# A change to a kernel

A Trainium2 kernel in Tile. Each change is traced through the code before it is run; then its result is given, and at the end why.

## The inputs

From the reference program:

~~~python
kernel_name = 'mk_conv_seq_d1_conv_nhwc256_79adce'
def setup_inputs(seed: int = 0):
    np.random.seed(seed)
    _w = jnp.asarray
    def _rec_inputs():
        import jax
        import jax.numpy as jnp
        _gk = jax.random.key(seed)
        x = -0.0002928 + 1 * jax.random.normal(jax.random.fold_in(_gk, 1), (4, 64, 64, 256), jnp.float32)
        return x
    x = _rec_inputs()
    def _L0_conv_setup():
        import jax, jax.numpy as jnp
        import numpy as np
        key = jax.random.key(seed)
        ks = jax.random.split(key, 8)
        B, W, H, C = (4, 64, 64, 256)
        C2 = C // 2
        s = 0.05
        x = jax.random.normal(ks[0], (B, W, H, C), dtype=jnp.float32)
        Wq = jax.random.normal(ks[1], (C, C2), dtype=jnp.float32) * s
        bq = jax.random.normal(ks[2], (C2,), dtype=jnp.float32) * s
        Wk = jax.random.normal(ks[3], (C, C2), dtype=jnp.float32) * s
        bk = jax.random.normal(ks[4], (C2,), dtype=jnp.float32) * s
        Wv = jax.random.normal(ks[5], (C, C), dtype=jnp.float32) * s
        bv = jax.random.normal(ks[6], (C,), dtype=jnp.float32) * s
        gamma = jnp.array([0.5], dtype=jnp.float32)
        return {'x': x, 'Wq': Wq, 'bq': bq, 'Wk': Wk, 'bk': bk, 'Wv': Wv, 'bv': bv, 'gamma': gamma}
    _L0_conv_all = _L0_conv_setup()
    _L0_conv_in = {k: v for k, v in _L0_conv_all.items() if k in ('Wq', 'bq', 'Wk', 'bk', 'Wv', 'bv', 'gamma', )}
    del _L0_conv_all
    return {
        "x": x,
        "L0_conv_Wq": _L0_conv_in["Wq"],
        "L0_conv_bq": _L0_conv_in["bq"],
        "L0_conv_Wk": _L0_conv_in["Wk"],
        "L0_conv_bk": _L0_conv_in["bk"],
        "L0_conv_Wv": _L0_conv_in["Wv"],
        "L0_conv_bv": _L0_conv_in["bv"],
        "L0_conv_gamma": _L0_conv_in["gamma"],
    }
~~~

## The kernel

This version passes the check below.

~~~python
from contextlib import ExitStack
from itertools import cycle
import concourse.bass as bass
import concourse.tile as tile
from concourse import mybir
from concourse.masks import make_identity
from concourse._compat import with_exitstack
F32 = mybir.dt.float32
F32R = mybir.dt.float32r
I32 = mybir.dt.int32
AF = mybir.ActivationFunctionType
ALU = mybir.AluOpType
AX = mybir.AxisListType
PSUM = bass.MemoryType.PSUM
DRAM = bass.MemoryType.DRAM
@with_exitstack
def kernel_body(
    ctx: ExitStack,
    tc: tile.TileContext,
    x: bass.AP,
    wq: bass.AP,
    bq: bass.AP,
    wk: bass.AP,
    bk: bass.AP,
    wv: bass.AP,
    bv: bass.AP,
    gamma: bass.AP,
    out: bass.AP,
):
    nc = tc.nc
    B, W, H, C = x.shape
    P = 128
    N = W * H
    C2 = C // 2
    NM = N // P
    KC = C // P
    NI = NM // 2
    Z_LOW, Z_HIGH = 2.0**-60, 2.0**80
    assert (C, C2, N, KC) == (256, P, 4096, 2)
    def columns(t, nb):
        return t.rearrange("b w h c -> b (w h c)").rearrange(
            "b (a s g f) -> b g a s f", a=P, s=2, f=nb
        )
    XB = 256
    xv = columns(x, XB)
    const = ctx.enter_context(tc.tile_pool(name="const", bufs=1))
    E = 2.0**-12
    UPPER = 1.0 - 2.0**-13
    REST = 1.0 / (1.0 + E)
    NB = 512
    NJ = NB // P
    NG = N // NB
    NU = NM // 2
    STEPS = NG * NU
    LOOK = 2
    xg, og = columns(x, NB), columns(out, NB)
    ident = const.tile([P, P], F32, name="ident")
    ones_r = const.tile([P, P], F32R, name="ones")
    ones = ones_r.bitcast(F32)
    again = const.tile([P, 1], I32, name="again")
    gam3 = const.tile([P, 3], F32, name="gam")
    gam, gam1, gam2 = (gam3[:, i : i + 1] for i in range(3))
    zs = const.tile([P, 1], F32, name="zs")
    rall = const.tile([P, B * NG, NJ], F32, name="rall")
    bias = const.tile([P, 2 * C2], F32, name="bias")
    bvs = const.tile([P, KC], F32, name="bvs")
    with ExitStack() as fast:
        fast.enter_context(tc.manual_schedule())
        pool = lambda name, bufs, **kw: fast.enter_context(
            tc.tile_pool(name=name, bufs=bufs, **kw)
        )
        qkv = pool("qkv", 1)
        ppool = pool("ppool", 2)
        work = pool("work", 2)
        kpool = pool("kpool", 3)
        dram = pool("dram", 2, space=DRAM)
        ps_e = pool("ps_e", 2, space=PSUM)
        ps_p = pool("ps_p", 1, space=PSUM)
        ps_o = pool("ps_o", 1, space=PSUM)
        vall = qkv.tile([P, NU, 2, 3, C], F32R, tag="v", name="v")
        wf = qkv.tile([P, 2, 3, KC, C], F32R, tag="wf", name="wf")
        zd = dram.tile([B * NG, P, NB], F32, tag="zd", name="zd", bufs=1)
        rd = dram.tile([B * NG, NB], F32, tag="rd", name="rd", bufs=1)
        xs4 = work.tile([P, 4, 2, XB], F32, tag="o", name="xs", bufs=1)
        raw = ppool.tile([P, 2, KC, C], F32, tag="x", name="raw")
        scaled = ppool.tile([P, 2, KC, C], F32, tag="x", name="scaled")
        nc.sync.dma_start(raw[:, 0, :, C2:], wk.rearrange("(k p) d -> p k d", p=P))
        nc.scalar.dma_start(raw[:, 0, :, :C2], wq.rearrange("(k p) d -> p k d", p=P))
        for s, engine in enumerate((nc.sync, nc.scalar)):
            engine.dma_start(xs4[:, 0, s], xv[0, 0][:, s])
        nc.sync.dma_start(raw[:, 1], wv.rearrange("(k p) e -> p k e", p=P))
        nc.gpsimd.memset(zs, 1.0)
        for eh in range(KC):
            nc.gpsimd.dma_start(bvs[:, eh : eh + 1], bv[eh * P : (eh + 1) * P].unsqueeze(1))
        rows = work.tile([P, XB], F32, tag="pf", name="rows")[:1]
        make_identity(nc, ident)
        nc.vector.tensor_scalar(ones_r, zs.to_broadcast([P, P]), 1.0, None, ALU.mult)
        nc.scalar.dma_start(rows[:, :C2], bq.unsqueeze(0))
        nc.scalar.dma_start(rows[:, C2:], bk.unsqueeze(0))
        nc.scalar.activation(zs, zs, AF.Exp)
        wp = ps_e.tile([P, P], F32, tag="e", name="wp")
        def warm(times):
            for _ in range(times):
                nc.tensor.matmul(wp, ones, ones, start=True, stop=True)
        warm(6)
        nc.gpsimd.dma_start(gam, gamma.partition_broadcast(P))
        qd, kf, vf, units, loads, now = {}, {}, {}, {}, {}, {}
        active, stores, xloads = [], [], []
        def proceed():
            for pieces in list(active):
                if next(pieces, StopIteration) is StopIteration:
                    active.remove(pieces)
        def split(h, l, d, y, two=False):
            nc.scalar.activation(h, y, AF.Identity, scale=UPPER * E)
            yield
            if two:
                nc.vector.scalar_tensor_tensor(
                    l, h.bitcast(F32), -1.0 / E, y, ALU.mult, ALU.add
                )
                nc.gpsimd.tensor_tensor(d, l.bitcast(F32), h.bitcast(F32), ALU.subtract)
                yield
                return
            for t, f in ((d, 1.0 / E + 1.0), (l, 1.0 / E)):
                nc.vector.scalar_tensor_tensor(t, h.bitcast(F32), -f, y, ALU.mult, ALU.add)
                yield
        def weights(w):
            y, c = scaled[:, w], E ** -(w + 1)
            engine = nc.gpsimd if w else nc.vector
            engine.tensor_scalar(y, raw[:, w], c, None, ALU.mult)
            h, l, d = (wf[:, w, f] for f in range(3))
            nc.scalar.activation(h, raw[:, w], AF.Identity, scale=UPPER * c)
            yield
            nc.vector.scalar_tensor_tensor(d, h.bitcast(F32), 1.0 + E, y, ALU.mult, ALU.subtract)
            yield
            nc.vector.tensor_tensor(l, y, h.bitcast(F32), ALU.subtract)
            yield
        def image(b):
            for g in range(NG):
                qd[b, g] = dram.tile([P, NJ, 3, P], F32, tag=f"qd{g}", name=f"qd_{b}_{g}")
            for t in range(NU):
                kf[b, t] = dram.tile([P, 2, 3, P], F32, tag=f"kf{t}", name=f"kf_{b}_{t}")
                vf[b, t] = dram.tile([P, 2, 3, C], F32, tag=f"vf{t}", name=f"vf_{b}_{t}")
        def bank(name, shape, b, ring):
            if b:
                tile_ = spare(name, shape)
                now["turn"] += 1
                return tile_
            pool, tag = next(rings[ring])
            return pool.tile(shape, F32, tag=tag, name=name)
        def spare(name, shape):
            pool, tag = now["banks"][now["turn"] % len(now["banks"])]
            return pool.tile(shape, F32, tag=tag, name=name)
        def x_pieces(t, b, i):
            pieces = xv[b, i].rearrange("(c j) s (k q i) -> q k j s c i", j=32, k=KC, q=4)
            for q in range(4):
                for k in range(KC):
                    to = t[q * 32 : (q + 1) * 32, k * XB : (k + 1) * XB]
                    yield to.rearrange("j (s c i) -> j s c i", s=2, c=4), pieces[q, k]
        BLOCKS = (8, 11, 14)
        def load_x(b, i):
            if b == B or i >= NI:
                return
            if b == 0:
                t = xs4[:, i % 4]
                if i in BLOCKS:
                    t = t.rearrange("p s f -> p (s f)")
                    for to, pieces in x_pieces(t, b, i):
                        nc.sync.dma_start(to, pieces)
                elif i:
                    nc.sync.dma_start(t, xv[b, i])
                loads["x", b, i] = t
                return
            pair = work.tile([P, 2, 2, XB], F32, tag="xd", name=f"x_{b}_{i}", bufs=1)
            for u in range(2):
                raw_x = pair[:, u].rearrange("p s f -> p (s f)")
                xloads.extend(x_pieces(raw_x, b, i + u))
                loads["x", b, i + u] = raw_x
        def transposed(b, i):
            xs = loads.pop(("x", b, i))
            tp = units["xt", b, i] = bank(f"xt_{b}_{i}", [P, KC, 2, P], b, 0)
            if b or i in BLOCKS:
                nc.vector.transpose(tp.rearrange("p k s a -> p (k s a)"), xs)
                return
            for k in range(KC):
                for s in range(2):
                    nc.tensor.transpose(tp[:, k, s, :], xs[:, s, k * P : (k + 1) * P], ident)
        def x_forms(b, i):
            y = units.pop(("xt", b, i))
            if b == 0:
                if i % 3 < 2:
                    f = ppool.tile([P, 3, KC, 2, P], F32R, tag="ld", name=f"xf_{b}_{i}")
                else:
                    f = work.tile([P, 4, KC, 2, P], F32R, tag="xf", name=f"xf_{b}_{i}", bufs=1)
                f = [f[:, j] for j in range(3)]
            else:
                if i % 2 == 0:
                    shape = [P, 2, KC, 2, 2, P]
                    f = work.tile(shape, F32R, tag="xf", name=f"xf_{b}_{i}", bufs=1)
                    d = work.tile([P, *shape[2:]], F32R, tag="xd", name=f"xd_{b}_{i}", bufs=1)
                    now["xf"] = [f[:, 0], f[:, 1], d]
                f = [y_[:, :, i % 2] for y_ in now["xf"]]
            units["xf", b, i] = f
            yield from split(*f, y, b == 0 and i > 1)
        def products(b, i, w, fs):
            xf = units["xf", b, i]
            if fs[0] == 2:
                ring = 1
                if b == 0 and w and i >= NI - 2:
                    ring = 0
                    next(rings[1])
                units[w, b, i] = bank(f"qv{w}_{b}_{i}", [P, 2, C], b, ring)
            to = units[w, b, i]
            for s in range(2):
                for f in fs:
                    for k in range(KC):
                        if w:
                            left, right = wf[:, 1, f, k, s * P : (s + 1) * P], xf[f][:, k]
                        else:
                            left, right = xf[f][:, k, s, :], wf[:, 0, f, k]
                        nc.tensor.matmul(
                            to[:, s, :],
                            left,
                            right.rearrange("p s a -> p (s a)") if w else right,
                            start=(f == 2 and s == k == 0),
                            stop=(f == 1 and k == KC - 1),
                            skip_group_check=True,
                        )
        def products_v(b, i, eh, fs):
            xf = now["xf"]
            if fs[0] == 2:
                units["v", b, i, eh] = bank(f"v{eh}_{b}_{i}", [P, 2, C], b, 1)
            to = units["v", b, i, eh]
            for f in fs:
                for k in range(KC):
                    nc.tensor.matmul(
                        to.rearrange("p u c -> p (u c)"),
                        wf[:, 1, f, k, eh * P : (eh + 1) * P],
                        xf[f][:, k].rearrange("p u s a -> p (u s a)"),
                        start=(f == 2 and k == 0),
                        stop=(f == 1 and k == KC - 1),
                        skip_group_check=True,
                    )
        def seed_qk(b, i):
            y = units[0, b, i]
            nc.vector.scalar_tensor_tensor(
                y, y, REST, bias.unsqueeze(1).to_broadcast([P, 2, C]), ALU.mult, ALU.add
            )
        def seed_v(i):
            y = units[1, 0, i]
            for eh in range(KC):
                nc.scalar.activation(
                    y[:, eh, :], y[:, eh, :], AF.Identity, bias=bvs[:, eh : eh + 1], scale=REST
                )
        def seed_v_pair(b, i, eh):
            y = units["v", b, i, eh]
            nc.scalar.activation(y, y, AF.Identity, bias=bvs[:, eh : eh + 1], scale=REST)
        def qk_forms(b, i):
            y = units.pop((0, b, i)).rearrange("p s (w a) -> p s w a", w=2)
            if b == 0 and i % 3 == 2:
                f = f3
            else:
                f = work.tile([P, 2, 2, 3, P], F32R, tag="pf", name=f"f_{b}_{i}")
            h = f[:, :, :, 0, :]
            nc.scalar.activation(h, y, AF.Identity, scale=UPPER / 64)
            yield
            for j, s, op in ((1, -64.0, ALU.add), (2, 64.0 * (1.0 + E), ALU.subtract)):
                nc.vector.scalar_tensor_tensor(
                    f[:, :, :, j, :], h.bitcast(F32), s, y, ALU.mult, op
                )
                yield
            for s in range(2):
                stores.append((kf[b, i // 2 + NU // 2 * s][:, i % 2], f[:, s, 1]))
                if b or s or i >= NJ:
                    stores.append((qd[b, i // NJ + NG // 2 * s][:, i % NJ], f[:, s, 0]))
                else:
                    stores.append((loads["q", 0, 0][:, i], f[:, s, 0]))
        def v_forms(i):
            y = units.pop((1, 0, i))
            units.pop(("xf", 0, i))
            yield from split(*(vall[:, i, :, f] for f in range(3)), y, i < NI - 2)
        def v_pair_forms(b, i, eh):
            y = units.pop(("v", b, i, eh))
            f = work.tile([P, 2, 3, C], F32R, tag="pf", name=f"vf{eh}_{b}_{i}")
            yield from split(*(f[:, :, j] for j in range(3)), y)
            for u in range(2):
                stores.append((vf[b, i + u][:, eh], f[:, u]))
        def store():
            for to, f in stores:
                if to.dtype == F32R:
                    nc.gpsimd.dma_start(to, f)
                else:
                    nc.sync.dma_start(to, f.bitcast(F32))
            stores.clear()
        def load_v(b, t, i):
            nc.gpsimd.dma_start(vall[:, t, i], vf[b, t][:, i])
        def q_tile(g, name, dtype=F32R):
            return work.tile([P, NJ, 3, P], dtype, tag=f"q{g % 2}", name=name, bufs=1)
        def load_q(b, g):
            loads["q", b, g] = q_tile(g, f"q_{b}_{g}")
            nc.gpsimd.dma_start(loads["q", b, g], qd[b, g])
        def load_k(n):
            b, u = divmod(n, STEPS)
            if b < B:
                t = kpool.tile([P, 2, 3, P], F32R, tag="k", name=f"k_{b}_{u}")
                nc.gpsimd.dma_start(t, kf[b, u % NU])
                loads["k", n] = t
        def forms(n, i, f):
            b, u = divmod(n, STEPS)
            return loads["k", n][:, i, f, :], loads["q", b, u // NU][:, :, f, :]
        def cross(n):
            if n >= B * STEPS:
                return
            for i in range(2):
                e = units["e", n, i] = ps_e.tile([P, NB], F32, tag="e", name=f"e_{n}_{i}")
                nc.tensor.matmul(e, *forms(n, i, 2), start=True, stop=False, skip_group_check=True)
                nc.scalar.mul(e, e, -REST)
        def energy(n):
            if n >= B * STEPS:
                return
            if n % NU:
                x = ppool.tile([P, 2, NB], F32, tag="x", name=f"x_{n}")
            else:
                x = ppool.tile([P, 2, NB], F32, tag="s", name=f"s_{n // NU}")
            units[n] = x
            for i in range(2):
                e = units.pop(("e", n, i))
                for f in range(2):
                    nc.tensor.matmul(
                        e, *forms(n, i, f), start=False, stop=(f == 1), skip_group_check=True
                    )
                nc.scalar.activation(x[:, i, :], e, AF.Exp, scale=(1.0 + E) ** 3 / E)
        def upper(n):
            if n >= B * STEPS:
                return
            h = ppool.tile([P, 2, NB], F32R, tag="h", name=f"h_{n}", bufs=3)
            nc.scalar.activation(h, units[n], AF.Identity, scale=UPPER)
            units[n] = units[n], h
        def halves(n):
            if n >= B * STEPS:
                return
            x, h = units[n]
            def summed():
                if n % NU:
                    s = now["s"]
                    nc.vector.tensor_tensor(s, s, x, ALU.add)
                else:
                    now["s"] = x
            def whole():
                s = now["sum"] = now["s"]
                nc.vector.tensor_tensor(s[:, 0, :], s[:, 0, :], s[:, 1, :], ALU.add)
            after = 0 < n < 5
            if not after:
                summed()
            if n % NU == NU - 1:
                whole()
            ld = ppool.tile([P, 2, 2, NB], F32R, tag="ld", name=f"ld_{n}")
            l, d = ld[:, 0], ld[:, 1]
            nc.vector.tensor_tensor(l, x, h.bitcast(F32), ALU.subtract)
            nc.vector.scalar_tensor_tensor(
                d, h.bitcast(F32), 1.0 + E, x, ALU.mult, ALU.subtract
            )
            if n == 2:
                next(vs)
                next(vs, None)
            if after:
                summed()
            units[n] = h, l, d
        def attend(n, j, order=(0, 1, 2)):
            t = n % NU
            if t == 0:
                for i, c in enumerate("ab"):
                    pool, tag = ps_o, f"{c}{j}"
                    if j and n >= (B - 1) * STEPS and n // NU % 2 == 0:
                        pool, tag = now["banks"][i]
                    now[c, j] = pool.tile([P, NB], F32, tag=tag, name=f"{c}{j}_{n // NU}")
            for f in order:
                to = now["ab"[f == 2], j]
                for i in (1, 0) if f == 1 else (0, 1):
                    nc.tensor.matmul(
                        to,
                        vall[:, t, i, f, j * P : (j + 1) * P],
                        units[n][f][:, i, :],
                        start=(t == 0 and i == 0 and f != 1),
                        stop=(t == NU - 1 and f != 0 and i == f // 2),
                        skip_group_check=True,
                    )
        def emptied(n, j, banks=None, only=None, vector=False):
            if j == 0:
                now["o"] = work.tile([P, 2, 2, NB], F32, tag="o", name=f"o_{n // NU}", bufs=1)
            for c, scale in enumerate((gam2, gam1)):
                if only in (None, c):
                    y = banks[c] if banks else now["ab"[c], j]
                    to = now["o"][:, c, j, :]
                    if vector:
                        nc.vector.tensor_scalar(to, y, scale, None, ALU.mult)
                    else:
                        nc.scalar.activation(to, y, AF.Identity, scale=scale)
        def finish(n, o, s):
            b, g = divmod(n, NG)
            r4 = rall[:, n, :]
            nc.sync.dma_start(zd[n], s[:, 0, :])
            yield
            y = q_tile(n, f"y_{n}", F32).rearrange("p j f a -> p (j f) a")
            for j in range(NJ):
                nc.sync.dma_start(
                    y[j * 32 : (j + 1) * 32, :NJ],
                    zd[n].rearrange("(a p) (j c) -> j p a c", p=32, j=NJ)[j],
                )
            for _ in range(3):
                yield
            nc.gpsimd.dma_start(o[:, 0], o[:, 1], accum_op=ALU.add)
            for _ in range(3):
                yield
            nc.vector.tensor_reduce(
                y[:, 4].rearrange("p (f c) -> p c f", f=NJ),
                y[:, :NJ].rearrange("p a (c f) -> p c f a", f=NJ),
                AX.X,
                ALU.add,
            )
            nc.vector.transpose(y[:, 5], y[:, 4])
            nc.vector.tensor_reduce(r4, y[:, 5].rearrange("p (f c) -> p f c", f=NJ), AX.X, ALU.add)
            nc.vector.reciprocal(r4, r4)
            nc.sync.dma_start(rd[n, :].rearrange("(p j) -> p j", j=NJ), r4)
            yield
            r = o[:, 1, 0]
            nc.sync.dma_start(r, rd[n, :].partition_broadcast(P))
            yield
            yield
            nc.vector.tensor_tensor(
                o[:, 0], o[:, 0], r.unsqueeze(1).to_broadcast([P, 2, NB]), ALU.mult
            )
            yield
            nc.gpsimd.dma_start(o[:, 0], xg[b, g], accum_op=ALU.add)
            for _ in range(3):
                yield
            nc.sync.dma_start(og[b, g], o[:, 0])
        def inside(ok, r):
            nc.vector.tensor_scalar(ok, r, 1.0 / Z_HIGH, None, ALU.is_ge)
            nc.vector.scalar_tensor_tensor(ok, r, 1.0 / Z_LOW, ok, ALU.is_le, ALU.mult)
        def finish_last(n, xr):
            b, g = B - 1, NG - 1
            S = now["sum"][:, 0, :]
            zp = ps_e.tile([P, NJ, 2], F32, tag="e", name="zp")
            for j in range(NJ):
                nc.tensor.matmul(
                    zp[:, j, :], S[:, j * P : (j + 1) * P], ones[:, :2], start=True, stop=True
                )
            attend(n, 0)
            r4 = rall[:, B * NG - 1, :]
            nc.vector.reciprocal(r4, zp[:, :, 0])
            o = work.tile([P, 2, NB], F32, tag="o", name="o_last", bufs=1)
            y0, y1 = o[:, 0, :], o[:, 1, :]
            nc.scalar.activation(y0, now["a", 0], AF.Identity, scale=gam2)
            ok = ppool.tile([P, 2, NB], F32, tag="x", name="last")[:, 0, : B * NG * NJ]
            inside(ok, rall.rearrange("p n j -> p (n j)"))
            nc.vector.tensor_reduce(zs, ok, AX.X, ALU.min)
            rp = ps_e.tile([P, NB], F32, tag="e", name="rp")
            for j in range(NJ):
                nc.tensor.matmul(
                    rp[:, j * P : (j + 1) * P],
                    r4[:, j : j + 1].to_broadcast([P, P]),
                    ident,
                    start=True,
                    stop=True,
                )
            np_ = ps_p.tile([P, 1], F32, tag="p0", name="np")
            nc.tensor.matmul(np_, ones, zs, start=True, stop=True)
            attend(n, 1, (2, 0, 1))
            nc.scalar.activation(y1, now["b", 1], AF.Identity, scale=gam1)
            nc.vector.scalar_tensor_tensor(y0, now["b", 0], gam1, y0, ALU.mult, ALU.add)
            nc.vector.tensor_scalar(again, np_, P - 0.5, None, ALU.is_lt)
            nc.vector.tensor_tensor(y0, y0, rp, ALU.mult)
            nc.vector.tensor_tensor(xr[:, 0, :], xr[:, 0, :], y0, ALU.add)
            nc.sync.dma_start(og[b, g][:, 0], xr[:, 0, :])
            nc.vector.scalar_tensor_tensor(y1, now["a", 1], gam2, y1, ALU.mult, ALU.add)
            nc.vector.tensor_tensor(y1, y1, rp, ALU.mult)
            nc.vector.tensor_tensor(xr[:, 1, :], xr[:, 1, :], y1, ALU.add)
            nc.sync.dma_start(og[b, g][:, 1], xr[:, 1, :])
        R = 2 * STEPS // NI
        def step(n, engine):
            if n < 0:
                return
            b, u = divmod(n, STEPS)
            i, r = divmod(u, R)
            b, i = b + 1, 2 * i
            if b >= B:
                return
            made = now["made"]
            def begin(key, pieces):
                made[key] = pieces
                next(pieces)
            if engine == "pe":
                if r == 5:
                    products(b, i, 0, (2,))
                    products(b, i + 1, 0, (2,))
                elif r == 6:
                    products(b, i, 0, (0, 1))
                    products(b, i + 1, 0, (0, 1))
                elif r in (9, 11):
                    products_v(b, i, r // 11, (2,))
                elif r in (10, 12):
                    products_v(b, i, r // 12, (0, 1))
            elif engine == "act":
                if r in (3, 4):
                    begin(("x", r - 3), x_forms(b, i + r - 3))
                elif r in (7, 8):
                    begin(("qk", r - 7), qk_forms(b, i + r - 7))
                elif r in (10, 12):
                    seed_v_pair(b, i, r // 12)
                    if r == 12:
                        load_x(b + (i + 2) // NI, (i + 2) % NI)
                elif r in (11, 13):
                    begin(("v", r // 13), v_pair_forms(b, i, r // 13))
            else:
                if r in (1, 2):
                    transposed(b, i + r - 1)
                elif r in (3, 4):
                    next(made["x", r - 3])
                    next(made["x", r - 3])
                elif r == 5:
                    seed_qk(b, i)
                    seed_qk(b, i + 1)
                elif 7 <= r <= 10:
                    next(made["qk", (r - 7) // 2])
                    if r % 2 == 0:
                        next(made["qk", (r - 7) // 2], None)
                elif 11 <= r <= 14:
                    next(made["v", (r - 11) // 2])
                    if r % 2 == 0:
                        next(made["v", (r - 11) // 2], None)
        now["made"] = {}
        now["turn"], now["banks"] = 0, [(ps_p, "p0"), (ps_p, "p1")]
        rings = cycle(now["banks"]), cycle([(ps_o, tag) for tag in ("a0", "b0", "a1", "b1")])
        image(0)
        loads["q", 0, 0] = q_tile(0, "q_0_0")
        f3 = q_tile(1, "f3").rearrange("p (s w) f a -> p s w f a", s=2)
        for i in range(4):
            load_x(0, i)
        transposed(0, 0)
        warm(2)
        w0, w1, x0 = weights(0), weights(1), x_forms(0, 0)
        for _ in range(3):
            next(w0)
        for _ in range(3):
            next(x0)
        bb = ps_e.tile([P, C], F32, tag="e", name="bb")
        nc.tensor.matmul(bb, ones[:1], rows, start=True, stop=True)
        nc.scalar.activation(bias, bb, AF.Identity, scale=REST)
        next(w1)
        nc.gpsimd.tensor_scalar(bvs, bvs, REST / E, None, ALU.mult)
        products(0, 0, 0, (2,))
        seed_qk(0, 0)
        transposed(0, 1)
        warm(1)
        load_x(0, 4)
        x1 = x_forms(0, 1)
        next(x1)
        next(w1)
        next(x1)
        next(w1)
        next(x1)
        nc.gpsimd.tensor_scalar(gam1, gam, 1.0 + E, None, ALU.mult)
        nc.gpsimd.tensor_scalar(gam2, gam1, 1.0 + E, None, ALU.mult)
        for i in range(NI):
            products(0, i, 0, (0, 1))
            qk = qk_forms(0, i)
            next(qk)
            if i == 0:
                products(0, 0, 1, (2,))
                seed_v(0)
                transposed(0, 2)
                load_x(0, 5)
                x2 = x_forms(0, 2)
                next(x2)
                next(x2)
            if i + 1 < NI:
                products(0, i + 1, 0, (2,))
                seed_qk(0, i + 1)
            next(qk)
            next(qk)
            next(qk, None)
            if i == NI - 1:
                next(vs)
                next(vs, None)
            products(0, i, 1, (0, 1))
            vs = v_forms(i)
            next(vs)
            if i < NI - 2:
                next(vs)
                next(vs, None)
            if i + 1 < NI:
                products(0, i + 1, 1, (2,))
                seed_v(i + 1)
            if i + 3 < NI:
                transposed(0, i + 3)
                for _ in x_forms(0, i + 3):
                    pass
            load_x(0, i + 6)
            store()
            if i in (7, 10):
                cross(i // 9)
            elif i in (8, 11):
                energy(i // 9)
            elif i in (9, 12):
                upper(i // 10)
            elif i == 14:
                halves(0)
            if i in (3, 6, 9):
                load_k(i // 3 - 1)
            elif i in (11, 13):
                load_k(i // 2 - 2)
        for n in range(B * STEPS):
            b, u = divmod(n, STEPS)
            g, t = divmod(u, NU)
            final = n == B * STEPS - 1
            if n == 0:
                image(1)
                load_x(1, 0)
            if u == STEPS - 5 and b + 2 < B:
                image(b + 2)
            if n == B * STEPS - 6:
                xr = ppool.tile([P, 2, NB], F32, tag="s", name="xr")
                nc.sync.dma_start(xr, xg[b, g])
            cross(n + LOOK)
            turn = t == NU - 1 and not final
            if t == 0 and n:
                upper(n + LOOK - 1)
            p = n - 2 + (n > 17)
            step(p, "act")
            late = n >= (B - 1) * STEPS
            if not final:
                attend(n, 0)
            if late and 1 <= t <= 2 and n > 1:
                emptied(n - 1 - t, 1, done, t - 1)
            energy(n + LOOK)
            load_k(n + LOOK + 3)
            store()
            if t == 0 and n:
                done = full
            if turn:
                emptied(n, 0)
            else:
                upper(n + LOOK)
            step(p, "pe")
            if turn:
                active.append(finish(n // NU, now["o"], now["s"]))
            if t == 0 and n and not late:
                emptied(n - 1, 1, done, vector=True)
            halves(n + 1)
            step(p, "dve")
            if final:
                finish_last(n, xr)
                break
            attend(n, 1)
            full = now["a", 1], now["b", 1]
            if n == 17:
                for engine in ("act", "pe", "dve"):
                    step(p + 1, engine)
            if t == 8 and n + NU < B * STEPS:
                load_q(*divmod(n // NU + 1, NG))
            for m in range(2 * NU):
                c, r = divmod(n + NU - 3 - 13 * m // 16, STEPS)
                if r == 0 and 0 < c < B:
                    load_v(c, m // 2, m % 2)
            proceed()
            for to, pieces in xloads[:6]:
                nc.sync.dma_start(to, pieces)
            del xloads[:6]
    NB = 512
    NG = N // NB
    NJ = NB // P
    NP = NM // 2
    with tc.If(nc.values_load(again[0:1, 0:1]) > 0), ExitStack() as general:
        pool = lambda name, bufs, **kw: general.enter_context(
            tc.tile_pool(name=name, bufs=bufs, **kw)
        )
        xpool, xtpool, qkv = pool("gx", 2), pool("gxt", 2), pool("gqkv", 1)
        ppool, work = pool("gp", NP + 2), pool("gw", 1)
        wqk_sb = qkv.tile([P, KC, 2 * C2], F32, tag="wqk", name="wqk_sb")
        nc.sync.dma_start(wqk_sb[:, :, :C2], wq.rearrange("(k p) d -> p k d", p=P))
        nc.sync.dma_start(wqk_sb[:, :, C2:], wk.rearrange("(k p) d -> p k d", p=P))
        wv_sb = qkv.tile([P, KC, C], F32, tag="wv", name="wv_sb")
        nc.sync.dma_start(wv_sb, wv.rearrange("(k p) e -> p k e", p=P))
        bqk_sb = qkv.tile([P, 2 * C2], F32, tag="bqk", name="bqk_sb")
        nc.gpsimd.dma_start(bqk_sb[:, :C2], bq.partition_broadcast(P))
        nc.gpsimd.dma_start(bqk_sb[:, C2:], bk.partition_broadcast(P))
        bv_sb = qkv.tile([P, KC], F32, tag="bv", name="bv_sb")
        for eh in range(KC):
            nc.gpsimd.dma_start(bv_sb[:, eh : eh + 1], bv[eh * P : (eh + 1) * P].unsqueeze(1))
        ps_s = pool("gs", 2, space=PSUM)
        ps_t = pool("gt", 2, space=PSUM)
        ps_o = pool("go", 1, space=PSUM)
        class Projection:
            def __init__(self, b, xpool, psum, xt_out, qk_out, v_out):
                self.b, self.xpool, self.psum = b, xpool, psum
                self.xt_out, self.qk_out, self.v_out = xt_out, qk_out, v_out
                self.xs, self.xt = {}, {}
            def load(self, g):
                if g < NI and g not in self.xs:
                    self.xs[g] = self.xpool.tile([P, 2, XB], F32, tag="x", name=f"x_{self.b}_{g}")
                    nc.sync.dma_start(self.xs[g], xv[self.b, g])
            def transposed(self, i):
                for g in range(i, i + 2):
                    self.load(g)
                pool, tag = self.psum()
                tp = pool.tile([P, KC, 2, P], F32, tag=tag, name=f"xt_{self.b}_{i}")
                for k in range(KC):
                    for s in range(2):
                        nc.tensor.transpose(
                            tp[:, k, s, :],
                            self.xs[i][:, s, k * P : (k + 1) * P],
                            ident,
                        )
                self.xt[i] = self.xt_out(i)
                nc.scalar.copy(self.xt[i], tp)
            def qk(self, i):
                pool, tag = self.psum()
                qk = pool.tile([P, 2, 2 * C2], F32, tag=tag, name=f"qk_{self.b}_{i}")
                for s in range(2):
                    for k in range(KC):
                        nc.tensor.matmul(
                            qk[:, s, :],
                            self.xt[i][:, k, s, :],
                            wqk_sb[:, k, :],
                            start=(k == 0),
                            stop=(k == KC - 1),
                        )
                for dst, o in self.qk_out(i):
                    w = dst.shape[2]
                    nc.vector.tensor_tensor(
                        dst,
                        qk[:, :, o : o + w],
                        bqk_sb[:, o : o + w].unsqueeze(1).to_broadcast([P, 2, w]),
                        ALU.add,
                    )
            def v(self, i):
                pool, tag = self.psum()
                vp = pool.tile([P, KC, C], F32, tag=tag, name=f"v_{self.b}_{i}")
                for eh in range(KC):
                    for k in range(KC):
                        nc.tensor.matmul(
                            vp[:, eh, :],
                            wv_sb[:, k, eh * P : (eh + 1) * P],
                            self.xt[i][:, k].rearrange("p s a -> p (s a)"),
                            start=(k == 0),
                            stop=(k == KC - 1),
                        )
                to, bias, scale = self.v_out(i)
                for eh in range(KC):
                    nc.scalar.activation(
                        to[:, eh, :],
                        vp[:, eh, :],
                        AF.Identity,
                        bias=bias[:, eh : eh + 1],
                        scale=scale,
                    )
        for b in range(B):
            pvT = qkv.tile([P, NM, C], F32, tag="pvT", name=f"gpvT_{b}")
            pq = qkv.tile([P, NM, P], F32, tag="pq", name=f"gpq_{b}")
            pk = qkv.tile([P, NM, P], F32, tag="pk", name=f"gpk_{b}")
            pqf = pq.rearrange("p j d -> p (j d)")
            pr = Projection(
                b,
                xpool,
                lambda: (ps_t, "t"),
                lambda i: xtpool.tile([P, KC, 2, P], F32, tag="xt", name=f"gxt_{b}_{i}"),
                lambda i: ((pq[:, i::NI, :], 0), (pk[:, i::NI, :], C2)),
                lambda i: (pvT[:, 2 * i : 2 * i + 2, :], bv_sb, 1.0),
            )
            for i in range(NI):
                pr.transposed(i)
                pr.qk(i)
                pr.v(i)
            for g in range(NG):
                ps = []
                mx = work.tile([P, 2, NB], F32, tag="mx", name=f"gmx_{b}_{g}")
                for t in range(NP):
                    sp = ps_s.tile([P, 2, NB], F32, tag="s", name=f"gs_{b}_{g}_{t}")
                    for h in range(2):
                        nc.tensor.matmul(
                            sp[:, h, :],
                            pk[:, 2 * t + h, :],
                            pqf[:, g * NB : (g + 1) * NB],
                            start=True,
                            stop=True,
                        )
                    p = ppool.tile([P, 2, NB], F32, tag="p", name=f"gp_{b}_{g}_{t}")
                    nc.scalar.copy(p, sp)
                    ps.append(p)
                    nc.vector.tensor_tensor(mx, mx if t else p, p, ALU.max)
                m1 = work.tile([P, NB], F32, tag="m1", name=f"gm1_{b}_{g}")
                nc.vector.tensor_tensor(m1, mx[:, 0, :], mx[:, 1, :], ALU.max)
                tp = ps_t.tile([P, NJ, P], F32, tag="t", name=f"gmt_{b}_{g}")
                for j in range(NJ):
                    nc.tensor.transpose(tp[:, j, :], m1[:, j * P : (j + 1) * P], ident)
                cm = work.tile([P, NJ], F32, tag="cm", name=f"gcm_{b}_{g}")
                nc.vector.tensor_reduce(cm, tp, AX.X, ALU.max)
                diag = work.tile([P, NJ, P], F32, tag="diag", name=f"gdiag_{b}_{g}")
                nc.vector.tensor_tensor(
                    diag,
                    ident.unsqueeze(1).to_broadcast([P, NJ, P]),
                    cm.unsqueeze(2).to_broadcast([P, NJ, P]),
                    ALU.mult,
                )
                sb = ps_t.tile([P, NB], F32, tag="t", name=f"gsb_{b}_{g}")
                nc.tensor.matmul(
                    sb, ones, diag.rearrange("p j n -> p (j n)"), start=True, stop=True
                )
                shift = work.tile([P, NB], F32, tag="shift", name=f"gshift_{b}_{g}")
                nc.vector.tensor_copy(shift, sb)
                ssum = work.tile([P, 2, NB], F32, tag="ssum", name=f"gssum_{b}_{g}")
                acc = [
                    ps_o.tile([P, NB], F32, tag=f"o{s}", name=f"go{s}_{b}_{g}")
                    for s in range(2)
                ]
                for t, p in enumerate(ps):
                    nc.vector.tensor_tensor(
                        p, p, shift.unsqueeze(1).to_broadcast([P, 2, NB]), ALU.subtract
                    )
                    nc.scalar.activation(p, p, AF.Exp)
                    if t == 0:
                        nc.vector.tensor_copy(ssum, p)
                    else:
                        nc.vector.tensor_tensor(ssum, ssum, p, ALU.add)
                    for h in range(2):
                        for s in range(2):
                            nc.tensor.matmul(
                                acc[s],
                                pvT[:, 2 * t + h, s * P : (s + 1) * P],
                                p[:, h, :],
                                start=(t == h == 0),
                                stop=(2 * t + h == NM - 1),
                            )
                xr = xpool.tile([P, 2, NB], F32, tag="xr", name=f"gxr_{b}_{g}")
                nc.sync.dma_start(xr, xg[b, g])
                nc.vector.tensor_tensor(ssum[:, 0, :], ssum[:, 0, :], ssum[:, 1, :], ALU.add)
                zb = ps_t.tile([P, NB], F32, tag="t", name=f"gzb_{b}_{g}")
                nc.tensor.matmul(zb, ones, ssum[:, 0, :], start=True, stop=True)
                r = work.tile([P, NB], F32, tag="r", name=f"gr_{b}_{g}")
                nc.vector.reciprocal(r, zb)
                for s in range(2):
                    y = work.tile([P, NB], F32, tag="y", name=f"gy_{b}_{g}_{s}")
                    nc.vector.scalar_tensor_tensor(y, r, gam, acc[s], ALU.mult, ALU.mult)
                    nc.vector.tensor_tensor(xr[:, s, :], xr[:, s, :], y, ALU.add)
                nc.sync.dma_start(og[b, g], xr)
_INS = [
    "x", "L0_conv_Wq", "L0_conv_bq", "L0_conv_Wk", "L0_conv_bk",
    "L0_conv_Wv", "L0_conv_bv", "L0_conv_gamma",
]
_OUT = (4, 64, 64, 256)
def kernel(**inputs):
    import numpy as _np
    import concourse.bacc as _bacc
    from concourse.bass_utils import run_bass_kernel_spmd as _run
    nc = _bacc.Bacc("TRN2", target_bir_lowering=False, num_devices=1)
    arrays, args = {}, []
    for name in _INS:
        a = _np.ascontiguousarray(inputs[name])
        arrays[f"in_{name}_dram"] = a
        args.append(
            nc.dram_tensor(
                f"in_{name}_dram", a.shape, mybir.dt.from_np(a.dtype), kind="ExternalInput"
            ).ap()
        )
    args.append(nc.dram_tensor("out_0_dram", _OUT, F32, kind="ExternalOutput").ap())
    with tile.TileContext(nc) as tc:
        kernel_body(tc, *args)
    r = _run(nc, [arrays], core_ids=[0])
    return r.results[0]["out_0_dram"]
~~~

## The check

Each version is built for the chip and then run in the instruction-level simulator with its race detector on. The run must end, and the outputs must be finite and agree with the reference within bounds. A version can fail by a data race, a semaphore race, a deadlock, NaN or inf, wrong values, a read of memory that it has not written, or a refusal by the build. The simulator fills memory that was never written with NaN and refuses most reads of bytes that still belong to an earlier tile. Tile gives a tile its slot at its first write; tiles of one tag take their slots in the order in which the code first writes them, while other ready work may be reordered; a deadlock over slots is found when the kernel is built.

## Change 1, to the kernel above

~~~diff
--- before.py
+++ after.py
@@ -103,9 +103,10 @@
             for _ in range(times):
                 nc.tensor.matmul(wp, ones, ones, start=True, stop=True)
         warm(6)
+        nc.tensor.matmul(wp[:, :64], ones, ones[:, :64], start=True, stop=True)
         nc.gpsimd.dma_start(gam, gamma.partition_broadcast(P))
         qd, kf, vf, units, loads, now = {}, {}, {}, {}, {}, {}
-        active, stores, xloads = [], [], []
+        active, stores, xloads, later = [], [], [], []
         def proceed():
             for pieces in list(active):
                 if next(pieces, StopIteration) is StopIteration:
@@ -156,16 +157,18 @@
                 for k in range(KC):
                     to = t[q * 32 : (q + 1) * 32, k * XB : (k + 1) * XB]
                     yield to.rearrange("j (s c i) -> j s c i", s=2, c=4), pieces[q, k]
-        BLOCKS = (8, 11, 14)
+        def issue(pieces):
+            for to, piece in xloads[:pieces]:
+                nc.sync.dma_start(to, piece)
+            del xloads[:pieces]
+        BLOCKS = (12, 15)
         def load_x(b, i):
             if b == B or i >= NI:
                 return
             if b == 0:
                 t = xs4[:, i % 4]
                 if i in BLOCKS:
-                    t = t.rearrange("p s f -> p (s f)")
-                    for to, pieces in x_pieces(t, b, i):
-                        nc.sync.dma_start(to, pieces)
+                    t = apart[:, BLOCKS.index(i)]
                 elif i:
                     nc.sync.dma_start(t, xv[b, i])
                 loads["x", b, i] = t
@@ -277,7 +280,7 @@
         def v_forms(i):
             y = units.pop((1, 0, i))
             units.pop(("xf", 0, i))
-            yield from split(*(vall[:, i, :, f] for f in range(3)), y, i < NI - 2)
+            yield from split(*(vall[:, i, :, f] for f in range(3)), y, True)
         def v_pair_forms(b, i, eh):
             y = units.pop(("v", b, i, eh))
             f = work.tile([P, 2, 3, C], F32R, tag="pf", name=f"vf{eh}_{b}_{i}")
@@ -359,9 +362,9 @@
             nc.vector.scalar_tensor_tensor(
                 d, h.bitcast(F32), 1.0 + E, x, ALU.mult, ALU.subtract
             )
-            if n == 2:
-                next(vs)
-                next(vs, None)
+            if n in (1, 2):
+                next(later[n - 1])
+                next(later[n - 1], None)
             if after:
                 summed()
             units[n] = h, l, d
@@ -536,6 +539,9 @@
         f3 = q_tile(1, "f3").rearrange("p (s w) f a -> p s w f a", s=2)
         for i in range(4):
             load_x(0, i)
+        apart = work.tile([P, 2, 2 * XB], F32, tag="xd", name="apart", bufs=1)
+        for u, i in enumerate(BLOCKS):
+            xloads.extend(x_pieces(apart[:, u], 0, i))
         transposed(0, 0)
         warm(2)
         w0, w1, x0 = weights(0), weights(1), x_forms(0, 0)
@@ -570,32 +576,36 @@
                 seed_v(0)
                 transposed(0, 2)
                 load_x(0, 5)
+                issue(2)
                 x2 = x_forms(0, 2)
                 next(x2)
                 next(x2)
             if i + 1 < NI:
                 products(0, i + 1, 0, (2,))
+                if i + 3 in BLOCKS:
+                    transposed(0, i + 3)
                 seed_qk(0, i + 1)
             next(qk)
             next(qk)
             next(qk, None)
-            if i == NI - 1:
-                next(vs)
-                next(vs, None)
             products(0, i, 1, (0, 1))
             vs = v_forms(i)
             next(vs)
             if i < NI - 2:
                 next(vs)
                 next(vs, None)
+            else:
+                later.append(vs)
             if i + 1 < NI:
                 products(0, i + 1, 1, (2,))
                 seed_v(i + 1)
             if i + 3 < NI:
-                transposed(0, i + 3)
+                if i + 3 not in BLOCKS:
+                    transposed(0, i + 3)
                 for _ in x_forms(0, i + 3):
                     pass
             load_x(0, i + 6)
+            issue({0: 4, 9: 2, 10: 2}.get(i, i < 5))
             store()
             if i in (7, 10):
                 cross(i // 9)
@@ -625,7 +635,7 @@
             turn = t == NU - 1 and not final
             if t == 0 and n:
                 upper(n + LOOK - 1)
-            p = n - 2 + (n > 17)
+            p = n - 3 + 2 * (n > 17)
             step(p, "act")
             late = n >= (B - 1) * STEPS
             if not final:
@@ -656,6 +666,7 @@
             if n == 17:
                 for engine in ("act", "pe", "dve"):
                     step(p + 1, engine)
+                    step(p + 2, engine)
             if t == 8 and n + NU < B * STEPS:
                 load_q(*divmod(n // NU + 1, NG))
             for m in range(2 * NU):
@@ -663,9 +674,7 @@
                 if r == 0 and 0 < c < B:
                     load_v(c, m // 2, m % 2)
             proceed()
-            for to, pieces in xloads[:6]:
-                nc.sync.dma_start(to, pieces)
-            del xloads[:6]
+            issue(6)
     NB = 512
     NG = N // NB
     NJ = NB // P
~~~

### Trace

1. The hunks in order.
- One 64-column matmul is added into `wp` (tag `e`), and a list `later` is added.
- `issue(pieces)` is new. `BLOCKS` goes from (8, 11, 14) to (12, 15), and those units read `apart[:, index]` instead of `xs4`.
- `v_forms` always passes two=True.
- `halves` finishes `later[n-1]` for n of 1 and 2.
- `apart`, tag `xd`, is [P, 2, 512] F32. `xloads` gets the pieces of units 12 and 15.
- In the image 0 loop there is `issue(2)`, an earlier `transposed` for blocks, deferred v forms for units 14 and 15, and `issue({0: 4, 9: 2, 10: 2}.get(i, i < 5))`.
- `p` becomes `n - 3 + 2 * (n > 17)`, with an added `step(p + 2, engine)` at n = 17.
- The closing load loop becomes `issue(6)`.

2. Added matmul: the output is `wp[:, :64]`, 256 bytes inside one bank. Its operands are `ones` and `ones[:, :64]`, both written by the `ones_r` instruction. It has start=True and sits behind `warm(6)` on the same engine. MATMULs start and complete in program order per the Trainium skill's TensorE page, "Matmul & The Clock Gate". Closed.

3. Space of tag `xd`: `apart` is 2 x 512 x 4 = 4096 bytes per partition. The pair [2, 2, 256] is 4096 and the `d` tile [2, 2, 2, 128] is 4096. The slot does not grow. The new name is bound before any `load_x(0, 12)`, which is first called at i = 6, so there is no name error.

4. Does the step shift break the production of image 1? STEPS = 8 * 16 = 128 and R = 16. n = 3 gives p = 0, and n = 17 gives p = 14 plus steps 15 and 16. n = 18 gives p = 17, and n = 19 gives 18. No step is skipped or repeated. Step 15 (r = 15) and step 16 (r = 0) match no branch. From n = 18 on, p = n - 1, the same as the old n - 2 + 1. The first `transposed(1, 0)` is at p = 1, n = 4. Closed.

5. Deferred v forms: at i = 14 and i = 15 `next(vs)` issues only `h`, and the generator goes to `later`. Units (1, 0, 14) and (1, 0, 15) take ring 0, that is p0 and p1, because `i >= NI - 2`. `halves(1)` runs at n = 0 and finishes `later[0]`; `halves(2)` runs at n = 1 and finishes `later[1]`. Could another tile take p0 or p1 sooner? The first image 1 tile there is xt at n = 4, after both reads. `attend` first reads `vall[:, 14]` at n = 14. With two=True, GpSimd reads `l` and `h`, both in SBUF, so no PSUM operand reaches it. Closed.

6. Early transposes: at i = 9, `transposed(0, 12)` takes a ring 0 bank after `products(0, 10, 0, (2,))`. xt 11 was already consumed by `x_forms(0, 11)` at i = 8. The later `x_forms(0, 12)` finds `units["xt", 0, 12]`. At i = 12 the same holds for unit 15. `loads["x", 0, 12]` is set at i = 6 and `loads["x", 0, 15]` at i = 9. The keys exist. Units 8, 11 and 14 now go through `xs4` with a plain load and PE transposes, and the two layouts agree with their consumers. The keys say nothing about the bytes, however.

7. Who writes `apart`? Only the entries of `xloads`, through `issue`. `x_pieces` loops q over 4 and k over KC = 2, so it yields 8 pieces per unit. Entries 0 to 7 are unit 12 and entries 8 to 15 are unit 15, 16 in all. Are they all issued before their reader?
- i = 0: `issue(2)`, then `issue(4)`: 6 issued.
- i = 1, 2, 3, 4: `get` returns `i < 5`, True, and a slice by True takes one entry: 7, 8, 9, 10.
- i = 5 to 8: False, slice `[:0]`, nothing: 10.
- i = 9: 2 entries: 12.
- i = 10: 2 entries: 14.
- i = 11: False: 14.
- i = 12: the transpose comes before the `issue` of its own trip, which is also False.

Unit 12 has its 8 pieces by the end of i = 2 and is read at i = 9, so it is complete. Unit 15 is read at i = 12 with only entries 8 to 13 issued, six of eight.

8. Which bytes are missing? Entries 14 and 15 are q = 3 with k = 0 and 1: `t[96:128, 0:256]` and `t[96:128, 256:512]` of `apart[:, 1]`. That is every byte of partitions 96 to 127 for that unit. `transposed(0, 15)` issues `nc.vector.transpose(tp.rearrange("p k s a -> p (k s a)"), xs)` over all 128 partitions and 512 columns.

9. Might another line write them first? `load_x(0, 15)` takes the BLOCKS arm, which only binds `t` and issues no DMA. The other `issue` call, `issue(6)`, is in the n loop, after the whole image 0 loop. There the two leftover entries go out at n = 0 at the head of the list, long after the reader. No earlier `xd` tile exists: `apart` is the tag's first tile, and the image 1 pair and `d` come later. So those bytes hold no data at i = 12. No dependency can repair this, since tracking follows program order and the writer comes later in it.

10. Leftover effect at n = 0: the two writes to `apart` precede the first writes of the image 1 pair in the list. The list then holds 18 entries and drains in three calls of 6, n = 0 to 2, before n = 4. Image 1 itself is not harmed.

11. Weighing: the matmul, the tag, the step shift, the deferred forms and the banks close. The piece count does not: 14 of 16 entries are issued before `transposed(0, 15)`, on every schedule. The forecast is that the Vector transpose reads 32 partitions of `apart[:, 1]` that nothing has written, met during image 0. NaN further on would be a consequence of that read, so the unwritten read ranks first.

Verdict before the run: it reads memory that it has not written, or goes out of bounds (chance of passing: 3 in 100).

### Result

The version read memory that it had not written, or went out of bounds.

~~~text
RuntimeError: Attempt to read data for sbuf tensor apart_169 (id: 22) accessed memory that's partially uninitialized
~~~

## Trying a fix

Steps 7 to 9 already found this fault: the message's partially uninitialized `apart_169` is `apart`, whose entries 14 and 15 are missing at `transposed(0, 15)`. The repair must issue two more entries before trip 12; extending the one-piece trips through 5 and 6 supplies both.

~~~diff
--- before.py
+++ after.py
@@ -606,5 +606,5 @@
                     pass
             load_x(0, i + 6)
-            issue({0: 4, 9: 2, 10: 2}.get(i, i < 5))
+            issue({0: 4, 9: 2, 10: 2}.get(i, i < 7))
             store()
             if i in (7, 10):
~~~

Issued entries become 6 at trip 0, 12 after trip 6, 14 after trip 9 and 16 after trip 10, so both units are complete before their transposes at trips 9 and 12. No tile or space is added, and the list is empty before image 1. Two DMAs move into earlier trips on the sync queue; a semaphore race there, or a fault hidden in the deferred v forms, is the remaining risk. Chance of passing: 86 in 100.

The patched version passed the check.

The run confirms that with 16 entries sent by the end of trip 10 the program ends with right values; it was not run on a chip. The patch cures the fault: real data now lands in program order before the read. The try counts two DMAs moved, but six entries go out earlier: 10 and 11 in trips 5 and 6 instead of trip 9, 12 and 13 in trip 9 instead of trip 10, and 14 and 15 in trip 10 instead of at n = 0. The deferred v forms and the step shift passed along with it, but no run tested either hunk alone.

## Why change 1 failed

The deciding rule, for this Vector transpose, is that memory never written may not be read; it comes from the check and the message. A writer that stands later in the program does not serve an earlier reader.

Before the change, `load_x` itself issued all eight pieces of a block unit, in an earlier trip than its transpose.

A chip would be harmed (not run): the code shows no earlier writer, so a quarter of unit 15's partitions would feed leftover bytes to the projections.

The trace in hindsight. The forecast was right, and by the real cause. Step 7 decided it with its count of pieces, which a recount bears out, and step 8 placed the hole. The message settles the doubt of step 9, whether any other line fills those bytes. The patched version keeps the step shift and the deferred v forms, so its pass under the check agrees with steps 4 and 5.

To carry over. When a change spreads queued loads over loop trips by a hand-written count, add up the pieces sent before each reader in program order and compare with the place in the queue of the last piece which that reader needs. Here a later drain of the same queue comes after the reader and does not help it.
